# A change to a kernel

A Trainium2 kernel in raw Bass. Each change is traced through the code before it is run; then its result is given, and at the end why.

## The inputs

From the reference program:

~~~python
kernel_name = 'mk_adaln_d2_jaxref_r4_0eeb25'
~~~

The reference program's inputs, by name, type and shape:

~~~text
L0_attn_x: float32 [16, 1024, 256]
L0_attn_W_ret: float32 [256, 256]
L0_attn_b_ret: float32 [256]
L0_attn_ln1_scale: float32 [256]
L0_attn_ln1_bias: float32 [256]
L0_attn_W1: float32 [256, 1024]
L0_attn_b1: float32 [1024]
L0_attn_W2: float32 [1024, 256]
L0_attn_b2: float32 [256]
L0_attn_ln2_scale: float32 [256]
L0_attn_ln2_bias: float32 [256]
L0_ffn_norm_weight: float32 [256]
L0_ffn_router_weight: float32 [16, 256]
L0_ffn_router_bias: float32 [16]
L0_ffn_fc1_weight: float32 [16, 1024, 256]
L0_ffn_fc1_bias: float32 [16, 1024]
L0_ffn_fc2_weight: float32 [16, 256, 1024]
L0_ffn_fc2_bias: float32 [16, 256]
L0_c: float32 [16, 256]
L0_wmod: float32 [256, 1536]
L1_attn_W_pe: float32 [16, 62]
L1_attn_b_pe: float32 [62]
L1_attn_stt_energy: float32 [1, 16, 1, 31]
L1_attn_W_fc: float32 [256, 256]
L1_attn_gamma: float32 [256]
L1_attn_beta: float32 [256]
L1_ffn_W1: float32 [256, 1024]
L1_ffn_b1: float32 [1024]
L1_ffn_W2: float32 [1024, 256]
L1_ffn_b2: float32 [256]
L1_c: float32 [16, 256]
L1_wmod: float32 [256, 1536]
~~~

## The kernel

This version passes the check below. Parts that the changes do not touch are left out, as marked.

~~~python
from contextlib import ExitStack
import concourse.bass as bass
from concourse import mybir
F32 = mybir.dt.float32
F32R = mybir.dt.float32r
BF16 = mybir.dt.bfloat16
I32 = mybir.dt.int32
U32 = mybir.dt.uint32
ALU = mybir.AluOpType
ACT = mybir.ActivationFunctionType
AX_X = mybir.AxisListType.X
P = 128
BANK = 512
class Engine:
    def __init__(self, name, sem):
        self.name, self.sem, self.count, self.queue, self.reached = name, sem, 0, [], {}
    def wait(self, *tokens):
        for token in tokens:
            if token is None:
                continue
            if isinstance(token, list):
                self.wait(*token)
                continue
            sem, value, key = token
            if self.reached.get(key, 0) < value:
                self.reached[key] = value
                self.queue.append(lambda e, s=sem, v=value: e.wait_ge(s, v))
    def quiet(self, instruction, *tokens):
        self.wait(*tokens)
        self.queue.append(instruction)
    def do(self, instruction, *tokens):
        self.wait(*tokens)
        self.count += 1
        self.queue.append(lambda e: instruction(e).then_inc(self.sem, 1))
        return (self.sem, self.count, self.name)
# ... lines 36 to 38 left out
        for instruction in self.queue:
            instruction(e)
class Lane:
    def __init__(self, name, sem):
        self.name, self.sem, self.count = name, sem, 0
    def send(self, engine, instruction, *tokens):
        engine.wait(*tokens)
        self.count += 16
        engine.queue.append(lambda e: instruction(e).then_inc(self.sem, 16))
        return (self.sem, self.count, self.name)
# ... lines 49 to 55 left out
    def idle(self, i):
        return self.free[i % len(self.buffers)]
    def used(self, i, *tokens):
        self.free[i % len(self.buffers)] = list(tokens)
class Core:
    def __init__(self, nc, ctx):
        self.nc, self.ctx, self.lanes, self.names = nc, ctx, {}, {}
        self.pe, self.act, self.dve, self.pool, self.sp = (
            Engine(n, ctx.enter_context(nc.semaphore("done_" + n))) for n in ("pe", "act", "dve", "pool", "sp"))
        self.engines = [self.pe, self.act, self.dve, self.pool, self.sp]
        self.banks = Ring([ctx.enter_context(nc.psum_tensor(f"bank{i}", [P, BANK], F32)) for i in range(8)])
    def lane(self, name):
        if name not in self.lanes:
            self.lanes[name] = Lane(name, self.ctx.enter_context(self.nc.semaphore("dma_" + name)))
        return self.lanes[name]
    def tile(self, ctx, name, shape, dt=F32):
        self.names[name] = self.names.get(name, 0) + 1
        if self.names[name] > 1:
            name = f"{name}_v{self.names[name]}"
        return ctx.enter_context(self.nc.sbuf_tensor(name, shape, dt))
    def split_tile(self, ctx, name, shape):
        return Split(self.tile(ctx, name + "_high", shape, F32R), self.tile(ctx, name + "_low", shape, F32R))
    def split_ring(self, ctx, name, n, shape):
        return Ring([self.split_tile(ctx, f"{name}{i}", shape) for i in range(n)])
    def ring(self, ctx, name, n, shape, dt=F32):
        return Ring([self.tile(ctx, f"{name}{i}", shape, dt) for i in range(n)])
    def everyone_waits_for_everyone(self):
        ends = [e.last() for e in self.engines] + [lane.last() for lane in self.lanes.values()]
        for e in self.engines:
            e.wait(*[t for t in ends if t is not None])
def pipeline(count, schedule):
    for step in range(count + max(lag for _, lag in schedule)):
# ... lines 88 to 92 left out
def inverse_root(core, scratch, variance, eps, *tokens):
    dve = core.dve
    v, half, t, y = (scratch[:, i, :] for i in range(4))
# ... lines 96 to 104 left out
def statistics(core, stats, moments, source, n, eps, scratch, *tokens):
# ... lines 106 to 108 left out
    dve.wait(a)
# ... lines 110 to 112 left out
class Split:
# ... lines 114 to 117 left out
    def pairs(self, other):
        return [(self.low, other.high), (self.high, other.low), (self.high, other.high)]
def split(core, full, parts, subtractor, *tokens):
    high = core.act.do(lambda e: e.copy(parts.high, full), *tokens)
    return subtractor.do(lambda e: e.tensor_tensor(parts.low, full, parts.high, ALU.subtract), high)
def transpose_into(core, bank, columns, source, ident, wait, rows=P):
    for i in range(columns):
        core.pe.wait(*wait)
        wait = ()
        step = (lambda e, i=i: e.transpose(bank[:, i * rows:(i + 1) * rows], source(i), ident[0:rows, 0:rows]))
        token = core.pe.do(step) if i == columns - 1 else core.pe.quiet(step)
    return token
def build(nc, A, out, debug=None):
    B, S, D = A["L0_attn_x"].shape
    T = B * S
    F = A["L0_attn_W1"].shape[1]
    E = A["L0_ffn_router_weight"].shape[0]
    CAP = T // E
    KD, KF = D // P, F // P
    NM = 6 * D
    HEADS, KW = A["L1_attn_stt_energy"].shape[1], A["L1_attn_stt_energy"].shape[3]
    assert D == 2 * P and S == 1024 and CAP == 1024 and E == 16
    ctx = ExitStack()
    with ctx:
        core = Core(nc, ctx)
        pe, act, dve, pool, sp = core.engines
# ... lines 144 to 151 left out
        TILE_T = 96
        NT = -(-S // TILE_T)
        BAND_SIZE = 1568 * P
        assert BAND_SIZE >= (TILE_T + 1) * (P + 1) * HEADS
        band_dram = [nc.dram_tensor(f"bands{i}", [NT, BAND_SIZE], F32, kind="Internal").ap() for i in range(2)]
        ident = core.tile(ctx, "ident", [P, P])
        cols = core.tile(ctx, "mod_columns", [P, 12, B])
# ... lines 159 to 164 left out
        mlp_weights = ExitStack()
        split_w1, split_w2 = core.split_tile(mlp_weights, "w1", [P, KD, F]), core.split_tile(mlp_weights, "w2", [P, KF, D])
        SHIFT0, SCALE0, SHIFT1A, SCALE1A, SHIFT1B, SCALE1B = range(0, 12, 2)
        with ExitStack() as part:
            rows_sent = []
            mod = [core.tile(part, f"mod{l}", [B, NM]) for l in range(2)]
            for l in range(2):
# ... lines 172 to 175 left out
                lane = core.lane(f"cond{l}")
                lane.send(sp, lambda e, l=l, cT=cT: e.dma_start(cT[:, :, :], A[f"L{l}_cT"].rearrange("(k p) b -> p k b", p=P)))
                got = lane.send(sp, lambda e, l=l, wm=wm: e.dma_start(wm[:, :, :], A[f"L{l}_wmod"].rearrange("(k p) n -> p k n", p=P)))
# ... lines 179 to 182 left out
                for n in range(NM // BANK):
                    u = 3 * l + n
                    for k in range(KD):
                        step = (lambda e, u=u, n=n, k=k, sc=sc, wm=wm: e.matmul(
# ... lines 187 to 190 left out
            for name, parts, k in (("L0_attn_W1", split_w1, KD), ("L0_attn_W2", split_w2, KF)):
                full = core.tile(part, name, [P, k, A[name].shape[1]])
                got = core.lane(name).send(sp, lambda e, full=full, name=name: e.dma_start(full[:, :, :], A[name].rearrange("(k p) n -> p k n", p=P)))
# ... lines 194 to 210 left out
            for i, name in enumerate(["L0_attn_ln2_scale", "L0_attn_ln2_bias", "L1_attn_gamma", "L1_attn_beta", "L1_ffn_b2"]):
                got = core.lane("vectors").send(sp, lambda e, i=i, name=name: e.dma_start(
# ... lines 213 to 215 left out
            dve.wait(a, got)
# ... lines 217 to 228 left out
            for n, (l, i) in enumerate(blocks):
                for k in range(KD):
                    step = (lambda e, n=n, l=l, i=i, k=k: e.transpose(
# ... lines 232 to 236 left out
        g = dict(B=B, S=S, D=D, T=T, F=F, E=E, CAP=CAP, KD=KD, KF=KF, HEADS=HEADS, KW=KW, TILE_T=TILE_T, NT=NT, BAND_SIZE=BAND_SIZE,
                 ident=ident, cols=cols, zero=zero, zero_ready=zero_ready,
# ... lines 239 to 254 left out
def retention(core, A, g, w1, w2):
    pe, act, dve, pool, sp = core.engines
    banks, ident, cols = core.banks, g["ident"], g["cols"]
    B, S, D, T, F, E, KD, KF = (g[n] for n in ("B", "S", "D", "T", "F", "E", "KD", "KF"))
    GT = BANK
    C = GT // P
# ... lines 261 to 265 left out
    with ExitStack() as part:
        def tile(name, shape, dt=F32):
            return core.tile(part, name, shape, dt)
        def ring(name, n, shape):
            return core.ring(part, name, n, shape)
        w_ret = tile("w_ret", [P, KD, D])
        w_router = tile("w_router", [P, KD, E])
        ret_bias, ln1_scale, ln1_bias, b1 = (tile(n, [P, k]) for n, k in (("ret_bias", KD), ("ln1_scale", KD), ("ln1_bias", KD), ("b1", KF)))
        router_bias = tile("router_bias", [E, 1])
        b2_row, nw_row = tile("b2_row", [P, D]), tile("nw_row", [P, D])
        half, zeros = tile("half", [P, 1]), tile("zeros", [P, g["BAND_SIZE"] // P])
        x, rows = ring("x", 6, [P, C, D]), ring("rows", 2, [P, 4, D])
        xh, h1T, th, q, r = ring("xh", 1, [P, C, D]), ring("h1T", 1, [P, KD, GT]), ring("th", 1, [P, KD, GT]), ring("q", 2, [P, KD, GT]), ring("r", 1, [P, KD, GT])
        xh2, h_full, g_full = ring("xh2", 1, [P, C, D]), ring("h_full", 2, [P, GT]), ring("g_full", 4, [P, GT])
# ... lines 280 to 287 left out
        lane = core.lane("weights")
        for dst, src in ((w_ret[:, :, :], A["L0_attn_W_ret"].rearrange("(k p) n -> p k n", p=P)),
                         (w_router[:, :, :], A["L0_ffn_router_wT"].rearrange("(k p) n -> p k n", p=P)),
                         (ret_bias[:, :], A["L0_attn_b_ret_c"]), (ln1_scale[:, :], A["L0_attn_ln1_scale_c"]),
                         (ln1_bias[:, :], A["L0_attn_ln1_bias_c"]), (b1[:, :], A["L0_attn_b1_c"]),
                         (router_bias[:, :], A["L0_ffn_router_bias"].rearrange("(e a) -> e a", a=1)),
                         (b2_row[:, :], A["L0_attn_b2"].rearrange("(a d) -> a d", a=1).to_broadcast([P, D])),
# ... lines 295 to 300 left out
        got_x, got_rows, done = {}, {}, {}
        def load(i):
# ... lines 303 to 306 left out
            if i < 2 * g["NT"]:
                size = g["BAND_SIZE"] // P
# ... lines 309 to 314 left out
        def norm_in(i):
            y, a = statistics(core, stats, moments, lambda c: x[i][:, c, :], C, 1e-5, scratch, got_x[i])
            dve.wait(a, xh.idle(i))
# ... lines 318 to 327 left out
        def to_features(i, source, ready, write):
            for k, u in enumerate(next_pair()):
                t = transpose_into(core, banks[u], C, lambda c, k=k: source[:, c, k * P:(k + 1) * P], ident, [ready, banks.idle(u)])
                banks.used(u, write(k, banks[u], t))
            return t
        def modulate(i):
            b = i // PER
            def write(k, bank, t):
                a = act.do(lambda e: e.activation(h1T[i][:, k, :], bank[:, :], ACT.Identity,
                                                  scale=cols[:, g["SCALE0"] + k, b:b + 1], bias=cols[:, g["SHIFT0"] + k, b:b + 1]), t, h1T.idle(i))
# ... lines 338 to 365 left out
        def norm_mid(i):
            pairs = next_pair()
# ... lines 368 to 376 left out
            dve.wait(a, xh2.idle(i))
# ... lines 378 to 382 left out
        def affine_mid(i):
            def write(k, bank, t):
                n = KD * i + k
                a = act.do(lambda e: e.activation(h_full[n][:, :], bank[:, :], ACT.Identity,
                                                  scale=ln1_scale[:, k:k + 1], bias=ln1_bias[:, k:k + 1]), t, h_full.idle(n))
# ... lines 388 to 392 left out
        def take_apart(i, f):
            n = KF * i + f
            done["gT", i] = split(core, g_full[n][:, :], act_T[i][:, f, :], pool, done["g", n], act_T.idle(i))
            g_full.used(n, done["gT", i])
        def expand(i, fs):
            for f in fs:
                u, n = 4 + f % 2, KF * i + f
                for k in range(KD):
                    for j, (w, h) in enumerate(w1[:, k, f * P:(f + 1) * P].pairs(hT[i][:, k, :])):
                        m = pe.do(lambda e, w=w, h=h, u=u, first=k + j == 0, final=k == KD - 1 and j == 2: e.matmul(
                            banks[u][:, :], w, h, start=first, stop=final), done["hT", i], banks.idle(u))
                a = act.do(lambda e, f=f, u=u, n=n: e.activation(g_full[n][:, :], banks[u][:, :], ACT.Gelu_apprx_tanh, bias=b1[:, f:f + 1]),
                           m, g_full.idle(n))
                banks.used(u, a)
                done["g", n] = a
                if f > 0:
                    take_apart(i, f - 1)
            if f == KF - 1:
                take_apart(i, f)
        def contract(i, c):
            u = 6 + c % 2
            chunk = slice(c * P, (c + 1) * P)
            pe.wait(done["gT", i], banks.idle(u), ident_r_ready)
            for f in range(KF):
                for j, (x_, w) in enumerate(act_T[i][:, f, chunk].pairs(w2[:, f, :])):
                    pe.quiet(lambda e, x_=x_, w=w, first=f + j == 0: e.matmul(banks[u][:, 0:D], x_, w, start=first, stop=False))
            for k in range(KD):
                for j, x_ in enumerate((hT[i].low, hT[i].high)):
                    m = pe.do(lambda e, k=k, x_=x_, final=k == KD - 1 and j == 1: e.matmul(
                        banks[u][:, k * P:(k + 1) * P], x_[:, k, chunk], ident_r[:, :], start=False, stop=final))
            if c == C - 1:
                act_T.used(i, m)
                hT.used(i, m)
            a = act.do(lambda e: e.copy(v[i][:, c, :], banks[u][:, 0:D]), m, v.idle(i))
            banks.used(u, a)
            done["v", i] = a
        def bcast(b, row):
            return rows[b][:, row:row + 1, :].to_broadcast([P, C, D])
        def norm_out(i):
            a = dve.do(lambda e: e.tensor_tensor(v[i][:, :, :], v[i][:, :, :], b2_row[:, :].unsqueeze(1).to_broadcast([P, C, D]), ALU.add), done["v", i])
            y, a = statistics(core, stats, moments, lambda c: v[i][:, c, :], C, 1e-5, scratch, a)
            dve.wait(a)
# ... lines 435 to 444 left out
        def residual(i):
# ... lines 446 to 449 left out
            dve.wait(a, h2.idle(i))
# ... lines 451 to 467 left out
        def rms_norm(i):
            y, a = inverse_root(core, scratch, sumsq[i][:, :], 1e-5, done["sumsq", i])
            dve.wait(xn.idle(i))
            dve.wait(a)
# ... lines 472 to 503 left out
def find_threshold(core, part, L, block_ones, ready):
    pe, act, dve, pool, sp = core.engines
# ... lines 506 to 527 left out
def experts(core, A, g):
    pe, act, dve, pool, sp = core.engines
    banks, ident = core.banks, g["ident"]
    D, T, F, E, KD, KF, CAP = (g[n] for n in ("D", "T", "F", "E", "KD", "KF", "CAP"))
    G = P // E
# ... lines 533 to 536 left out
    HT = CAP // 2
    C = HT // P
    NI = 2 * E
    with ExitStack() as part:
        def tile(name, shape, dt=F32):
            return core.tile(part, name, shape, dt)
        def ring(name, n, shape, dt=F32):
            return core.ring(part, name, n, shape, dt)
# ... lines 545 to 547 left out
        b1 = tile("fc1_bias", [P, E, KF])
        L = tile("logits", [P, W])
# ... lines 550 to 554 left out
        xg_full, hidden_full = ring("xg_full", 2, [P, HT]), ring("hidden_full", 4, [P, HT])
        xgT, hidden = core.split_ring(part, "xgT", 1, [P, KD, HT]), core.split_ring(part, "hidden", 1, [P, KF, HT])
        w1_full, w2_full, b2_row = ring("fc1_full", 1, [P, KD, F]), ring("fc2_full", 1, [P, KF, D]), ring("fc2_bias", 2, [P, D])
        w1, w2 = core.split_ring(part, "fc1", 1, [P, KD, F]), core.split_ring(part, "fc2", 1, [P, KF, D])
# ... lines 559 to 562 left out
        parts = ring("id_parts", 2, [P, 2 * G])
        idx = ring("idx", 4, [P, G], U32)
        lane = core.lane("routing_in")
        for dst, src in ((L[:, :], g["logit_dram"].rearrange("e (g t) -> (e g) t", g=G)),
                         (block_ones[:, :], A["block_ones"]), (block_below[:, :], A["block_below"]), (f1[:, 0:P], A["iota_row"]),
                         (small[:, 0:1], A["iota_column"]), (f2[:, 0:P], A["chunk_ids"]),
                         (b1[:, :, :], A["L0_ffn_fc1_bias_c"].rearrange("p (e k) -> p e k", e=E))):
            ready = lane.send(sp, lambda e, dst=dst, src=src: e.dma_start(dst, src))
        done = {}
# ... lines 572 to 595 left out
        dve.wait(a)
# ... lines 597 to 673 left out
        def listing(i, piece):
# ... lines 675 to 677 left out
            for c in range(PC):
                for gr in range(G):
                    end = c == PC - 1 and gr == G - 1
                    step = (lambda e, c=c, gr=gr, first=opening and c == 0 and gr == 0, final=closing and end: e.matmul(
# ... lines 682 to 693 left out
        def fetch(i):
# ... lines 695 to 697 left out
            pool.wait(done["idx", x], xg.idle(i))
# ... lines 699 to 712 left out
        def fetch_gates(i):
            x, h = i // 2, i % 2
            pool.wait(done["gates"], gg.idle(i))
# ... lines 716 to 729 left out
        def take_apart(i, f):
            n = KF * i + f
            done["hidden", i] = split(core, hidden_full[n][:, :], hidden[i][:, f, :], dve, done["h", n], hidden.idle(i))
            hidden_full.used(n, done["hidden", i])
        def expand(i, fs):
            x = i // 2
            for f in fs:
                u, n = 4 + f % 2, KF * i + f
                for k in range(KD):
                    for j, (w, h) in enumerate(w1[x][:, k, f * P:(f + 1) * P].pairs(xgT[i][:, k, :])):
                        m = pe.do(lambda e, w=w, h=h, u=u, first=k + j == 0, final=k == KD - 1 and j == 2: e.matmul(
                            banks[u][:, :], w, h, start=first, stop=final), done["xgT", i], done["w1", x], banks.idle(u))
                a = act.do(lambda e, f=f, u=u, n=n: e.activation(hidden_full[n][:, :], banks[u][:, :], ACT.Gelu, bias=b1[:, x, f:f + 1]),
                           m, hidden_full.idle(n))
                banks.used(u, a)
                done["h", n] = a
                if f > 0:
                    take_apart(i, f - 1)
            if f == KF - 1:
                take_apart(i, f)
                xgT.used(i, m)
                w1.used(x, m)
        def contract(i, c):
            x, h = i // 2, i % 2
            u = 6 + c % 2
            chunk = slice(c * P, (c + 1) * P)
            pe.wait(done["hidden", i], done["w2", x], banks.idle(u))
            for f in range(KF):
                for j, (h_, w) in enumerate(hidden[i][:, f, chunk].pairs(w2[x][:, f, :])):
                    final = f == KF - 1 and j == 2
                    step = (lambda e, h_=h_, w=w, first=f + j == 0, final=final: e.matmul(banks[u][:, 0:D], h_, w, start=first, stop=final))
                    if final:
                        m = pe.do(step)
                    else:
                        pe.quiet(step)
            a = act.do(lambda e: e.activation(ys[i][:, c, :], banks[u][:, 0:D], ACT.Copy, scale=gg[i][:, c, x:x + 1]), m, done["gg", i], ys.idle(i))
            banks.used(u, a)
            if c == C - 1:
                hidden.used(i, m)
                w2.used(x, m)
                done["gated", i] = a
        def add_bias(i):
            x = i // 2
            dve.wait(done["gated", i], done["b2", x], done["gg", i])
            for c in range(C):
                a = dve.do(lambda e, c=c: e.scalar_tensor_tensor(out=ys[i][:, c, :], in0=b2_row[x][:, :], scalar=gg[i][:, c, x:x + 1],
                                                                 in1=ys[i][:, c, :], op0=ALU.mult, op1=ALU.add))
# ... lines 777 to 779 left out
        def scatter(i):
            x, h = i // 2, i % 2
            pool.wait(done["ys", i], done.get(("sc", 2 * x - 1)), done.get(("sc", 2 * x - 2)))
            for c in range(C):
                col = idx[x][:, h * C + c:h * C + c + 1]
                done["sc", i] = core.lane(f"sc{i % 4}").send(pool, lambda e, c=c, col=col: e.indirect_dma_start(
                    g["moe_dram"], bass.IndirectOffsetOnAxis(ap=col, axis=0), ys[i][:, c, :], None, compute_op=ALU.add))
            ys.used(i, done["sc", i])
            if h == 1:
                idx.used(x, done["sc", i], done["sc", i - 1])
        pipeline(NI, [
            (next_weights, 3), (fetch_gates, 3), (turn, 4),
            (part_of(listing, 3), 1), (fetch, 2), (part_of(contract, 0), 5), (part_of(take_w1, 0), 4), (part_of(mark, 0), 0),
            (part_of(contract, 1), 5), (part_of(take_w1, 1), 4), (part_of(mark, 1), 0), (part_of(contract, 2), 5),
            (part_of(listing, 0), 0), (part_of(mark, 2), 0), (part_of(contract, 3), 5), (part_of(listing, 1), 0), (add_bias, 5),
            (part_of(expand, (0, 1)), 4), (part_of(take_w2, 0), 4), (part_of(mark, 3), 0), (part_of(expand, (2,)), 4), (scatter, 5),
            (part_of(listing, 2), 0), (part_of(expand, (3, 4, 5)), 4), (part_of(take_w2, 1), 4), (part_of(expand, (6, 7)), 4),
        ])
        core.everyone_waits_for_everyone()
def layer_one(core, A, g):
    pe, act, dve, pool, sp = core.engines
    banks, ident, cols = core.banks, g["ident"], g["cols"]
    B, S, D, T, KD, H, KW, TT, NT = (g[n] for n in ("B", "S", "D", "T", "KD", "HEADS", "KW", "TILE_T", "NT"))
    F = A["L1_ffn_W1"].shape[1]
# ... lines 804 to 809 stand in the diff
    BC = 4
    x1_dram = g["x1_dram"].rearrange("(b c p) d -> b p c d", c=C, p=P)
    moe_dram = g["moe_dram"].rearrange("(b c p) d -> b p c d", c=C, p=P)
    out_dram = g["out"].rearrange("b (c p) d -> b c p d", p=P)
    with ExitStack() as part:
        def tile(name, shape, dt=F32):
# ... lines 816 to 831 stand in the diff
        o = ring("o", 2, [P, D])
        stats, moments, scratch = tile("l1_stats", [P, HC, 6]), tile("l1_moments", [P, HC, 2]), tile("l1_scratch", [P, 4, HC])
        small_bank, expand_bank, contract_bank = (Ring([banks[u] for u in us]) for us in ((0, 1, 2, 3), (4, 5), (6, 7)))
        uses = [0]
        def take():
            uses[0] += 1
            return uses[0]
# ... lines 839 to 852 stand in the diff
        done = {}
        def load(b, half):
            n = 2 * b + half
            cs = slice(half * HC, (half + 1) * HC)
            if half == 0:
                done["row_in", b] = core.lane("row_in").send(sp, lambda e: e.dma_start(
                    row_in[b][:, :], g["row1_dram"][b:b + 1, 0:D].to_broadcast([P, D])), row_in.idle(b))
            done["x1", n] = core.lane(f"l1_x{n % 7}").send(sp, lambda e: e.dma_start(x2[n][:, :, :], x1_dram[b][:, cs, :]), x2.idle(n))
            done["moe", n] = core.lane(f"l1_moe{n % 2}").send(sp, lambda e: e.dma_start(moe[n][:, :, :], moe_dram[b][:, cs, :]), moe.idle(n))
        def join(b, half):
            n = 2 * b + half
            bc = row_in[b][:, :].unsqueeze(1).to_broadcast([P, HC, D])
            done["gained", n] = pool.do(lambda e: e.tensor_tensor(moe[n][:, :, :], moe[n][:, :, :], bc, ALU.mult), done["moe", n], done["row_in", b])
            if half == 1:
                row_in.used(b, done["gained", n])
# ... lines 868 to 876 stand in the diff
            done["xh", n] = a
        def to_features(b, half, source, ready, target, scale, shift, free):
            for k in range(KD):
                u = take()
                t = transpose_into(core, small_bank[u], HC, lambda c, k=k: source[:, c, k * P:(k + 1) * P], ident, [ready, small_bank.idle(u)])
                a = act.do(lambda e, k=k, u=u: e.activation(target(k), small_bank[u][:, :], ACT.Identity, scale=cols[:, g[scale] + k, b:b + 1],
                                                            bias=cols[:, g[shift] + k, b:b + 1]), t, free)
                small_bank.used(u, a)
            return t, a
        def turn_in(b, half):
            n = 2 * b + half
            t, a = to_features(b, half, xh[n], done["xh", n], lambda k: h3T[b][:, k, half * BANK:(half + 1) * BANK], "SCALE1A", "SHIFT1A", h3T.idle(b))
            xh.used(n, t)
            done["h3T", b] = a
        def average(b, k):
            view = avgT[b][:, k, PAD:PAD + S]
            a = dve.do(lambda e: e.tensor_tensor_scan(view, h3T[b][:, k, :], g["zero"][:, 0:1].to_broadcast([P, S]), 0.0, ALU.add, ALU.add),
                       done["h3T", b], avgT.idle(b), weights)
            done["avgT", b] = dve.do(lambda e: e.tensor_tensor(view, view, per_count[:, :], ALU.mult), a)
        def kernel_product(b, c, j):
            n, u = b * C + c, take()
            m = pe.do(lambda e: e.matmul(small_bank[u][:, 0:2 * HJ * KW], avgT[b][:, j, PAD + c * P:PAD + (c + 1) * P],
                                         w_pe[:, :, :, :].rearrange("p a j k -> p (a j k)"), start=True, stop=True),
                      done["avgT", b], weights, small_bank.idle(u))
            a = dve.do(lambda e: e.tensor_tensor(
                pc[n][:, :, j * HJ:(j + 1) * HJ, :], small_bank[u][:, 0:2 * HJ * KW].rearrange("p (a j k) -> p a j k", a=2, j=HJ),
                pe_bias[:, :, :].unsqueeze(2).to_broadcast([P, 2, HJ, KW]), ALU.add), m, pc.idle(n))
            small_bank.used(u, a)
            done["pc", n] = a
        def gate(b, c):
            n = b * C + c
# ... lines 908 to 932 stand in the diff
                i, tt = t // TT, t % TT
                rows = min(TT - tt, (c + 1) * P - t)
                off = tt * row + (PAD - KW + 1) * H
                dst = g["band_dram"][b % 2][i:i + 1, off:off + rows * row].rearrange("a (n r) -> (a n) r", r=row)[:, 0:KW * H]
                src = w[n][t - c * P:t - c * P + rows, :, :].rearrange("p k h -> p (k h)")
                sent = core.lane(f"w{n % 2}").send(sp, lambda e, dst=dst, src=src: e.dma_start(dst, src), a, done.get(("band", b - 2, i)))
                t += rows
            w.used(n, sent)
            done["w", b, c] = sent
        def load_band(n):
            b, i = divmod(n, NT)
            if b == B:
                return
            chunks = range(i * TT // P, min(C - 1, (i * TT + TT - 1) // P) + 1)
            done["band", b, i] = core.lane(f"band{n % 2}").send(sp, lambda e: e.dma_start(
                band[n][:, :, :].rearrange("t s h -> t (s h)"), g["band_dram"][b % 2][i:i + 1, 0:TT * P * H].rearrange("a (t r) -> (a t) r", t=TT)),
                band.idle(n), *[done["w", b, c] for c in chunks])
        def band_turn(b, i, qs):
            n = b * NT + i
            for q in qs:
                u = take()
                for j in range(BC):
                    h = q * BC + j
                    step = lambda e, h=h, j=j, u=u: e.transpose(small_bank[u][:, j * TT:(j + 1) * TT], band[n][:, :, h], ident[0:TT, 0:TT])
                    if j < BC - 1:
                        pe.quiet(step, done["band", b, i], small_bank.idle(u))
                    else:
                        t = pe.do(step)
                a = act.do(lambda e, q=q, u=u: e.copy(bandT[n][:, q * BC:(q + 1) * BC, :].rearrange("p h t -> p (h t)"), small_bank[u][:, 0:BC * TT]),
# ... lines 962 to 967 left out
        def window_turn(b, i):
            n, u = b * NT + i, take()
            for k in range(KD):
                t = pe.do(lambda e, k=k: e.transpose(small_bank[u][:, k * P:(k + 1) * P], avgT[b][:, k, i * TT:i * TT + P], ident[:, :]),
                          small_bank.idle(u), pads_ready)
            if i == NT - 1:
                avgT.used(b, t)
            a = act.do(lambda e: e.copy(window[n][:, :], small_bank[u][:, 0:D]), t, window.idle(n))
            small_bank.used(u, a)
            done["window", n] = a
        def band_product(b, i):
            n, u = b * NT + i, take()
            for h in range(H):
                step = lambda e, h=h: e.matmul(small_bank[u][0:TT, h * HD:(h + 1) * HD], bandT[n][:, h, :], window[n][:, h * HD:(h + 1) * HD],
                                               start=True, stop=True)
                if h < H - 1:
                    pe.quiet(step, done["bandT", n], done["window", n], small_bank.idle(u))
                else:
                    m = pe.do(step)
            bandT.used(n, m)
            window.used(n, m)
            a = act.do(lambda e: e.copy(conv[n][:, :], small_bank[u][0:TT, 0:D]), m, conv.idle(n))
            small_bank.used(u, a)
            done["conv", n] = a
        def conv_turn(b, i):
            n, u = b * NT + i, take()
            size = min(TT, S - i * TT)
            for k in range(KD):
# ... lines 996 to 1009 stand in the diff
                                                  start=False, stop=k == KD - 1))
# ... lines 1011 to 1018 stand in the diff
                row_mid[b][:, :, :].rearrange("p a d -> p (a d)"), g["row1_dram"][b:b + 1, D:3 * D].to_broadcast([P, 2 * D])), row_mid.idle(b))
        def load_out_rows(b):
            done["row_out", b] = core.lane("row_out").send(sp, lambda e: e.dma_start(
                row_out[b][:, :, :].rearrange("p a d -> p (a d)"), g["row1_dram"][b:b + 1, 3 * D:5 * D].to_broadcast([P, 2 * D])), row_out.idle(b))
        def norm_mid_a(b, half):
            n = 2 * b + half
            y, a = statistics(core, stats, moments, lambda c: v[n][:, c, :], HC, 1e-6, scratch, done["v", n])
            dve.wait(a)
            for c in range(HC):
                a = dve.do(lambda e, c=c: e.tensor_scalar(v[n][:, c, :], v[n][:, c, :], moments[:, c, 0:1], y[:, c:c + 1], ALU.subtract, ALU.mult))
            bc = lambda r: row_mid[b][:, r:r + 1, :].to_broadcast([P, HC, D])
            pool.do(lambda e: e.tensor_tensor(x2[n][:, :, :], x2[n][:, :, :], bc(1), ALU.add), done["row_mid", b], done["xh", n])
            a = pool.do(lambda e: e.tensor_tensor(v[n][:, :, :], v[n][:, :, :], bc(0), ALU.mult), a)
            if half == 1:
                row_mid.used(b, a)
            done["mid", n] = a
        def norm_mid_b(b, half):
            n = 2 * b + half
            a = dve.do(lambda e: e.tensor_tensor(x2[n][:, :, :], x2[n][:, :, :], v[n][:, :, :], ALU.add), done["mid", n])
            y, a = statistics(core, stats, moments, lambda c: x2[n][:, c, :], HC, 1e-5, scratch, a)
            dve.wait(a)
            for c in range(HC):
                a = dve.do(lambda e, c=c: e.tensor_scalar(v[n][:, c, :], x2[n][:, c, :], moments[:, c, 0:1], y[:, c:c + 1], ALU.subtract, ALU.mult))
# ... lines 1042 to 1081 stand in the diff
            plan.append((place, len(plan), lambda b: stage(b, *args), lag))
        at(0.0, 3, load_out_rows)
        at(2.0, 2, load_rows)
        at(0.3, 0, load, 0)
        at(3.5, 0, join, 0)
        at(4.5, 0, norm_in, 0)
        at(6.9, 0, load, 1)
        at(8.5, 0, join, 1)
        at(10.0, 0, norm_in, 1)
        at(0.0, 1, turn_in, 0)
        at(0.15, 1, turn_in, 1)
        at(0.4, 1, average, 0)
        at(0.6, 1, average, 1)
        for c in range(C):
            start = 1.8 + 1.25 * c
            for j in range(KD):
                at(start + 0.4 * j, 1, kernel_product, c, j)
            at(start + 0.75, 1, gate, c)
            at(start + 1.05, 1, energies, c)
            at(start + 1.5, 1, exponentials, c)
            at(start + 2.0, 1, softmax, c)
        at(6.0, 1, lambda b: [load_band(n) for n in range(2)] if b == 0 else None)
        mixed = 0
        for i in range(NT):
            at(i + 0.1, 2, band_turn, i, (0, 1))
            at(i + 0.4, 2, window_turn, i)
            at(i + 0.6, 2, band_turn, i, (2, 3))
            at(i + 1.2, 2, band_product, i)
            at(i + 1.7, 2, conv_turn, i)
            while mixed < C and (mixed + 1) * P <= (i + 1) * TT:
                at(i + 2.05, 2, mix, mixed)
                mixed += 1
        while mixed < C:
            at(NT + 1.3, 2, mix, mixed)
# ... lines 1116 to 1132 stand in the diff
    return vector.reshape(-1, P).T
def kernel(**inputs):
    import numpy as np
    import concourse.bacc as bacc
    from concourse.bass_utils import run_bass_kernel_spmd
    x = {name: np.asarray(a) for name, a in inputs.items()}
    B, S, D = x["L0_attn_x"].shape
    E = x["L0_ffn_router_weight"].shape[0]
    keep = ["L0_attn_x", "L0_attn_W_ret", "L0_attn_W1", "L0_attn_W2", "L0_attn_b2", "L0_attn_ln2_scale", "L0_attn_ln2_bias",
            "L0_ffn_norm_weight", "L0_ffn_router_bias", "L0_ffn_router_weight", "L0_ffn_fc2_bias", "L0_wmod", "L1_wmod",
            "L1_attn_W_pe", "L1_attn_b_pe", "L1_attn_stt_energy", "L1_attn_gamma", "L1_attn_beta", "L1_ffn_W1", "L1_ffn_W2", "L1_ffn_b2"]
    arrays = {n: x[n] for n in keep}
    arrays["L0_cT"], arrays["L1_cT"] = x["L0_c"].T, x["L1_c"].T
    arrays["L0_ffn_router_wT"] = x["L0_ffn_router_weight"].T
    arrays["L0_ffn_fc1_wT"] = x["L0_ffn_fc1_weight"].transpose(0, 2, 1)
    arrays["L0_ffn_fc2_wT"] = x["L0_ffn_fc2_weight"].transpose(0, 2, 1)
    arrays["L1_attn_W_fcT"] = x["L1_attn_W_fc"].T
    for n in ("L0_attn_b_ret", "L0_attn_ln1_scale", "L0_attn_ln1_bias", "L0_attn_b1", "L0_ffn_fc1_bias", "L1_ffn_b1"):
        arrays[n + "_c"] = columns(x[n])
    p = np.arange(P)
    G = P // E
# ... lines 1154 to 1159 left out
    arrays["chunk_ids"] = np.tile((gr * (B * S // G // P) + c).astype(np.float32), (P, 1))
    arrays["per_count"] = (np.float32(1) / np.arange(1, S + 1, dtype=np.float32)).reshape(1, S)
    nc = bacc.Bacc("TRN2", target_bir_lowering=False, num_devices=1)
    feed, A = {}, {}
    for name, a in arrays.items():
        a = np.ascontiguousarray(a)
        feed[f"in_{name}"] = a
        A[name] = nc.dram_tensor(f"in_{name}", a.shape, mybir.dt.from_np(a.dtype), kind="ExternalInput").ap()
# ... lines 1168 to 1171 left out
~~~

## The check

Each version is built for the chip and then run in the instruction-level simulator with its race detector on. The run must end, and the outputs must be finite and agree with the reference within bounds. A version can fail by a data race, a semaphore race, a deadlock, NaN or inf, wrong values, a read of memory that it has not written, or a refusal by the build. The simulator fills memory that was never written with NaN and refuses most reads of bytes that still belong to an earlier tile. The race detector takes semaphore waits and drains, with what follows from them, as order. Queue order serves between TensorE's matmuls and transposes, except in the row-tile case below; on another engine it does not order a compute instruction's write after an earlier compute instruction's read, whatever the distance. It also counts as data races, when nothing orders them, two engines on one PSUM bank and 32-partition quadrant, reads included; two matmuls from different row tiles of one tiling mode into one bank and quadrant; and two Pool instructions in which different Q7 cores both read or both write the same 16 partitions, the cores being counted from each operand's start partition. A wait on an engine's compute instruction covers its earlier compute instructions. Most reads of SBUF or PSUM bytes last written under another tensor's name are refused, padding included.

## Change 1, to the kernel above

~~~diff
--- before.py
+++ after.py
@@ -804,6 +804,8 @@
     KF = F // P
     C = S // P
     HC = C // 2
+    QC = HC // 2
+    QT = QC * P
     HD = D // H
     PAD = P - TT
     HJ = P // HD
@@ -816,16 +818,21 @@
             return core.tile(part, name, shape, dt)
         def ring(name, n, shape):
             return core.ring(part, name, n, shape)
-        w_fc, w1, w2 = tile("w_fc", [P, KD, D]), tile("l1_w1", [P, KD, F]), tile("l1_w2", [P, KF, D])
+        w_fc = tile("w_fc", [P, KD, D])
+        w1, w2 = core.split_tile(part, "l1_w1", [P, KD, F]), core.split_tile(part, "l1_w2", [P, KF, D])
         w_pe = tile("w_pe", [P, 2, HJ, KW])
         pe_bias, energy = tile("pe_bias", [P, 2, KW]), tile("energy", [P, H, KW])
         b1, per_count = tile("l1_b1", [P, KF]), tile("per_count", [P, S])
-        x2, moe, xh, v = (ring(n, k, [P, HC, D]) for n, k in (("x2_", 7), ("moe", 2), ("l1_xh", 2), ("l1_v", 2)))
-        h4T, hidden = ring("h4T", 2, [P, KD, BANK]), ring("l1_hidden", 1, [P, KF, BANK])
+        x2, moe, v = (ring(n, k, [P, HC, D]) for n, k in (("x2_", 7), ("moe", 2), ("l1_v", 2)))
+        xh = moe
+        h4T, h_full = core.split_ring(part, "h4T", 1, [P, KD, BANK]), ring("l1_h_full", 1, [P, BANK])
+        hidden, hidden_full = core.split_ring(part, "l1_hidden", 1, [P, KF, QT]), ring("l1_hidden_full", 3, [P, QT])
         row_in, row_mid, row_out = ring("row_in", 1, [P, D]), ring("row_mid", 1, [P, 2, D]), ring("row_out", 1, [P, 2, D])
         h3T, avgT = ring("h3T", 2, [P, KD, S]), ring("avgT", 2, [P, KD, PAD + S + PAD])
-        convT = ring("convT", 1, [P, KD, S])
-        pc, e1, w = ring("pc", 2, [P, 2, H, KW]), ring("e1", 3, [P, H, KW]), ring("w", 2, [P, KW, H])
+        CIRCLE = 3 * P
+        assert CIRCLE == 4 * TT
+        convT = tile("convT", [P, KD, CIRCLE])
+        pc, w = ring("pc", 3, [P, 2, H, KW]), ring("w", 2, [P, KW, H])
         top, total = ring("top", 2, [P, H]), ring("total", 2, [P, H])
         band, bandT = ring("band", 2, [TT, P, H]), ring("bandT", 2, [P, H, TT])
         window, conv = ring("window", 2, [P, D]), ring("conv", 2, [TT, D])
@@ -839,14 +846,20 @@
         a = pool.do(lambda e: e.memset(w_pe[:, :, :, :], 0.0))
         lane = core.lane("l1_weights")
         loads = [(w_fc[:, :, :], A["L1_attn_W_fcT"].rearrange("(k p) n -> p k n", p=P)),
-                 (w1[:, :, :], A["L1_ffn_W1"].rearrange("(k p) n -> p k n", p=P)),
-                 (w2[:, :, :], A["L1_ffn_W2"].rearrange("(k p) n -> p k n", p=P)),
                  (pe_bias[:, :, :].rearrange("p a k -> p (a k)"), A["L1_attn_b_pe"].rearrange("(a d) -> a d", a=1).to_broadcast([P, 2 * KW])),
                  (energy[:, :, :].rearrange("p h k -> p (h k)"), A["L1_attn_stt_energy"].rearrange("a h b k -> (a b) (h k)").to_broadcast([P, H * KW])),
                  (b1[:, :], A["L1_ffn_b1_c"]), (per_count[:, :], A["per_count"].to_broadcast([P, S]))]
         loads += [(w_pe[j * HD:(j + 1) * HD, :, j, :], A["L1_attn_W_pe"].rearrange("d (a k) -> d a k", a=2)) for j in range(HJ)]
         for dst, src in loads:
             weights = lane.send(sp, lambda e, dst=dst, src=src: e.dma_start(dst, src), a)
+        w1_rows, w2_rows = (A[n].rearrange("(k p) n -> p k n", p=P) for n in ("L1_ffn_W1", "L1_ffn_W2"))
+        quarters = [(w1[:, k:k + 1, :], w1_rows[:, k:k + 1, :], F) for k in range(KD)]
+        quarters += [(w2[:, k:k + KF // 2, :], w2_rows[:, k:k + KF // 2, :], D) for k in (0, KF // 2)]
+        for n, (parts, src, width) in enumerate(quarters):
+            full = x2[n + 3][:, :, :].rearrange("p c d -> p (c d)").rearrange("p (k n) -> p k n", n=width)
+            got = core.lane(f"l1_mlp{n}").send(sp, lambda e, full=full, src=src: e.dma_start(full, src))
+            mlp_weights = split(core, full, parts, dve, got)
+            x2.used(n + 3, mlp_weights)
         for i in range(2):
             pool.quiet(lambda e, i=i: e.memset(avgT[i][:, :, 0:PAD], 0.0))
             pads_ready = pool.do(lambda e, i=i: e.memset(avgT[i][:, :, PAD + S:], 0.0))
@@ -868,9 +881,7 @@
         def norm_in(b, half):
             n = 2 * b + half
             a = dve.do(lambda e: e.tensor_tensor(x2[n][:, :, :], x2[n][:, :, :], moe[n][:, :, :], ALU.add), done["gained", n], done["x1", n])
-            moe.used(n, a)
             y, a = statistics(core, stats, moments, lambda c: x2[n][:, c, :], HC, 1e-5, scratch, a)
-            dve.wait(xh.idle(n))
             dve.wait(a)
             for c in range(HC):
                 a = dve.do(lambda e, c=c: e.tensor_scalar(xh[n][:, c, :], x2[n][:, c, :], moments[:, c, 0:1], y[:, c:c + 1], ALU.subtract, ALU.mult))
@@ -908,25 +919,25 @@
             done["gate", n] = act.do(lambda e: e.activation(pc[n][:, 1, :, :], pc[n][:, 1, :, :], ACT.Tanh, scale=0.5), done["pc", n])
         def energies(b, c):
             n = b * C + c
-            a = dve.do(lambda e: e.scalar_tensor_tensor(out=e1[n][:, :, :], in0=pc[n][:, 1, :, :], scalar=1.0, in1=pc[n][:, 0, :, :],
-                                                        op0=ALU.add, op1=ALU.mult), done["gate", n], e1.idle(n))
-            pc.used(n, a)
-            a = dve.do(lambda e: e.scalar_tensor_tensor(out=e1[n][:, :, :], in0=e1[n][:, :, :], scalar=0.5, in1=energy[:, :, :],
+            e1 = pc[n][:, 0, :, :]
+            a = dve.do(lambda e: e.scalar_tensor_tensor(out=e1, in0=pc[n][:, 1, :, :], scalar=1.0, in1=e1,
+                                                        op0=ALU.add, op1=ALU.mult), done["gate", n])
+            a = dve.do(lambda e: e.scalar_tensor_tensor(out=e1, in0=e1, scalar=0.5, in1=energy[:, :, :],
                                                         op0=ALU.mult, op1=ALU.add), a)
-            a = dve.do(lambda e: e.tensor_reduce(top[n][:, :], e1[n][:, :, :], AX_X, ALU.max), a, top.idle(n))
-            a = pool.do(lambda e: e.tensor_tensor(e1[n][:, :, :], e1[n][:, :, :], top[n][:, :].unsqueeze(2).to_broadcast([P, H, KW]), ALU.subtract), a)
+            a = dve.do(lambda e: e.tensor_reduce(top[n][:, :], e1, AX_X, ALU.max), a, top.idle(n))
+            a = pool.do(lambda e: e.tensor_tensor(e1, e1, top[n][:, :].unsqueeze(2).to_broadcast([P, H, KW]), ALU.subtract), a)
             top.used(n, a)
             done["energy", n] = a
         def exponentials(b, c):
             n = b * C + c
-            done["exp", n] = act.do(lambda e: e.activation(e1[n][:, :, :], e1[n][:, :, :], ACT.Exp), done["energy", n])
+            done["exp", n] = act.do(lambda e: e.activation(pc[n][:, 0, :, :], pc[n][:, 0, :, :], ACT.Exp), done["energy", n])
         def softmax(b, c):
             n = b * C + c
-            a = dve.do(lambda e: e.tensor_reduce(total[n][:, :], e1[n][:, :, :], AX_X, ALU.add), done["exp", n])
+            a = dve.do(lambda e: e.tensor_reduce(total[n][:, :], pc[n][:, 0, :, :], AX_X, ALU.add), done["exp", n])
             a = dve.do(lambda e: e.reciprocal(total[n][:, :], total[n][:, :]), a)
-            a = dve.do(lambda e: e.tensor_tensor(w[n][:, :, :].rearrange("p k h -> p h k"), e1[n][:, :, :],
+            a = dve.do(lambda e: e.tensor_tensor(w[n][:, :, :].rearrange("p k h -> p h k"), pc[n][:, 0, :, :],
                                                  total[n][:, :].unsqueeze(2).to_broadcast([P, H, KW]), ALU.mult), a, w.idle(n))
-            e1.used(n, a)
+            pc.used(n, a)
             row = (P + 1) * H
             t = c * P
             while t < (c + 1) * P:
@@ -996,14 +1007,16 @@
                 t = pe.do(lambda e, k=k: e.transpose(small_bank[u][:, k * TT:(k + 1) * TT], conv[n][:, k * P:(k + 1) * P], ident[0:TT, 0:TT]),
                           done["conv", n], small_bank.idle(u))
             conv.used(n, t)
-            a = act.do(lambda e: e.copy(convT[b][:, :, i * TT:i * TT + size],
-                                        small_bank[u][:, 0:KD * TT].rearrange("p (k t) -> p k t", k=KD)[:, :, 0:size]), t, convT.idle(b))
+            before = done.get(("mixed", b, ((i - 4) * TT + TT - 1) // P) if i >= 4 else ("mixed", b - 1, C - 1))
+            place = i * TT % CIRCLE
+            a = act.do(lambda e: e.copy(convT[:, :, place:place + size],
+                                        small_bank[u][:, 0:KD * TT].rearrange("p (k t) -> p k t", k=KD)[:, :, 0:size]), t, before)
             small_bank.used(u, a)
             done["convT", b] = a
         def mix(b, c):
             n, u = 2 * b + c // HC, take()
             for k in range(KD):
-                pe.quiet(lambda e, k=k: e.matmul(small_bank[u][:, 0:D], convT[b][:, k, c * P:(c + 1) * P], w_fc[:, k, :], start=k == 0, stop=False),
+                pe.quiet(lambda e, k=k: e.matmul(small_bank[u][:, 0:D], convT[:, k, c * P % CIRCLE:c * P % CIRCLE + P], w_fc[:, k, :], start=k == 0, stop=False),
                          done["convT", b], small_bank.idle(u))
             for k in range(KD):
                 m = pe.do(lambda e, k=k: e.matmul(small_bank[u][:, k * P:(k + 1) * P], h3T[b][:, k, c * P:(c + 1) * P], ident[:, :],
@@ -1011,8 +1024,8 @@
             a = act.do(lambda e: e.copy(v[n][:, c % HC, :], small_bank[u][:, 0:D]), m, v.idle(n))
             small_bank.used(u, a)
             done["v", n] = a
+            done["mixed", b, c] = m
             if c == C - 1:
-                convT.used(b, m)
                 h3T.used(b, m)
         def load_rows(b):
             done["row_mid", b] = core.lane("row_mid").send(sp, lambda e: e.dma_start(
@@ -1042,40 +1055,60 @@
             done["h4", n] = a
         def turn_mid(b, half):
             n = 2 * b + half
-            t, a = to_features(b, half, v[n], done["h4", n], lambda k: h4T[n][:, k, :], "SCALE1B", "SHIFT1B", h4T.idle(n))
+            for k in range(KD):
+                u, m = take(), KD * n + k
+                t = transpose_into(core, small_bank[u], HC, lambda c, k=k: v[n][:, c, k * P:(k + 1) * P], ident, [done["h4", n], small_bank.idle(u)])
+                a = act.do(lambda e, k=k, u=u, m=m: e.activation(h_full[m][:, :], small_bank[u][:, :], ACT.Identity, scale=cols[:, g["SCALE1B"] + k, b:b + 1],
+                                                                 bias=cols[:, g["SHIFT1B"] + k, b:b + 1]), t, h_full.idle(m))
+                small_bank.used(u, a)
+                a = split(core, h_full[m][:, :], h4T[n][:, k, :], dve, a, h4T.idle(n))
+                h_full.used(m, a)
             v.used(n, t)
             done["h4T", n] = a
-        def expand(b, half, f):
-            n, u = 2 * b + half, f
+        def take_apart(b, quarter, f):
+            q = 4 * b + quarter
+            n = KF * q + f
+            done["hidden", q] = split(core, hidden_full[n][:, :], hidden[q][:, f, :], pool, done["relu", n], hidden.idle(q))
+            hidden_full.used(n, done["hidden", q])
+        def expand(b, quarter, f):
+            q, h, u = 4 * b + quarter, 2 * b + quarter // 2, f
+            n = KF * q + f
+            tokens = slice(quarter % 2 * QT, (quarter % 2 + 1) * QT)
+            pe.wait(done["h4T", h], mlp_weights, expand_bank.idle(u))
             for k in range(KD):
-                m = pe.do(lambda e, k=k: e.matmul(expand_bank[u][:, :], w1[:, k, f * P:(f + 1) * P], h4T[n][:, k, :],
-                                                  start=k == 0, stop=k == KD - 1), done["h4T", n], expand_bank.idle(u))
-            a = act.do(lambda e: e.activation(hidden[n][:, f, :], expand_bank[u][:, :], ACT.Relu, bias=b1[:, f:f + 1]), m, hidden.idle(n))
+                for j, (w_, x_) in enumerate(w1[:, k, f * P:(f + 1) * P].pairs(h4T[h][:, k, tokens])):
+                    m = pe.do(lambda e, w_=w_, x_=x_, first=k + j == 0, final=k == KD - 1 and j == 2: e.matmul(
+                        expand_bank[u][:, 0:QT], w_, x_, start=first, stop=final))
+            a = act.do(lambda e: e.activation(hidden_full[n][:, :], expand_bank[u][:, 0:QT], ACT.Relu, bias=b1[:, f:f + 1]), m, hidden_full.idle(n))
             expand_bank.used(u, a)
-            done["hidden", n] = a
+            done["relu", n] = a
+            if f > 0:
+                take_apart(b, quarter, f - 1)
             if f == KF - 1:
-                h4T.used(n, m)
+                take_apart(b, quarter, f)
+                if quarter % 2 == 1:
+                    h4T.used(h, m)
         def row_gain(b, half):
             n = 2 * b + half
             bc = row_out[b][:, 1:2, :].to_broadcast([P, HC, D])
             done["x3", n] = pool.do(lambda e: e.tensor_tensor(x2[n][:, :, :], x2[n][:, :, :], bc, ALU.add), done["row_out", b], done["h4", n])
-        def contract(b, half, c):
-            n, u = 2 * b + half, c
+        def contract(b, quarter, c):
+            q, n, u = 4 * b + quarter, 2 * b + quarter // 2, c
+            place = quarter % 2 * QC + c
+            pe.wait(done["hidden", q], contract_bank.idle(u))
             for f in range(KF):
-                step = (lambda e, f=f: e.matmul(contract_bank[u][:, 0:D], hidden[n][:, f, c * P:(c + 1) * P], w2[:, f, :], start=f == 0, stop=f == KF - 1))
-                if f == KF - 1:
-                    m = pe.do(step)
-                else:
-                    pe.quiet(step, done["hidden", n], contract_bank.idle(u))
-            if c == HC - 1:
-                hidden.used(n, m)
+                for j, (x_, w_) in enumerate(hidden[q][:, f, c * P:(c + 1) * P].pairs(w2[:, f, :])):
+                    m = pe.do(lambda e, x_=x_, w_=w_, first=f + j == 0, final=f == KF - 1 and j == 2: e.matmul(
+                        contract_bank[u][:, 0:D], x_, w_, start=first, stop=final))
+            if c == QC - 1:
+                hidden.used(q, m)
             a = dve.do(lambda e: e.tensor_tensor(o[c][:, :], contract_bank[u][:, 0:D], row_out[b][:, 0, :], ALU.mult), m, done["row_out", b], o.idle(c))
             contract_bank.used(u, a)
-            a = dve.do(lambda e: e.tensor_tensor(o[c][:, :], o[c][:, :], x2[n][:, c, :], ALU.add), a, done["x3", n])
-            o.used(c, core.lane(f"out{c % 2}").send(sp, lambda e: e.dma_start(out_dram[b, half * HC + c], o[c][:, :]), a))
-            if c == HC - 1:
+            a = dve.do(lambda e: e.tensor_tensor(o[c][:, :], o[c][:, :], x2[n][:, place, :], ALU.add), a, done["x3", n])
+            o.used(c, core.lane(f"out{c % 2}").send(sp, lambda e: e.dma_start(out_dram[b, quarter * QC + c], o[c][:, :]), a))
+            if place == HC - 1:
                 x2.used(n, a)
-                if half == 1:
+                if quarter == 3:
                     row_out.used(b, a)
         plan = []
         def at(place, lag, stage, *args):
@@ -1116,17 +1149,18 @@
             mixed += 1
         at(7.4, 2, norm_mid_a, 0)
         at(8.8, 2, norm_mid_b, 0)
-        at(11.1, 2, turn_mid, 0)
+        at(11.7, 2, turn_mid, 0)
         at(0.2, 3, norm_mid_a, 1)
         at(1.7, 3, norm_mid_b, 1)
-        at(4.2, 3, turn_mid, 1)
+        at(5.1, 3, turn_mid, 1)
         at(0.9, 3, row_gain, 0)
         at(4.3, 3, row_gain, 1)
-        for half in range(2):
+        for quarter in range(4):
+            start = 3.25 * quarter + 0.2
             for f in range(KF):
-                at(6.4 * half + 0.4 * f + 0.25, 3, expand, half, f)
-            for c in range(HC):
-                at(6.4 * half + 3.45 + 0.8 * c, 3, contract, half, c)
+                at(start + 0.2 * f, 3, expand, quarter, f)
+            for c in range(QC):
+                at(start + 2.0 + 0.6 * c, 3, contract, quarter, c)
         pipeline(B, [(stage, lag) for _, _, stage, lag in sorted(plan, key=lambda z: z[:2])])
         core.everyone_waits_for_everyone()
 def columns(vector):
~~~

### Trace

1. The diff, in order.
   - Constants: QC and QT are added.
   - Tiles: w1/w2 become split pairs. The separate xh goes (`xh = moe`). h4T is a split ring of 1 with h_full; hidden is a split ring of 1, QT wide, with hidden_full of 3. convT becomes one 3·P circle. pc goes to 3 slots and e1 goes.
   - Weight loading: MLP weights are staged through x2 slots 3..6 on lanes `l1_mlp0..3`.
   - norm_in: two moe/xh lines are removed.
   - energies/exponentials/softmax work in place in `pc[n][:, 0]`.
   - conv_turn/mix: circular columns and `done["mixed", b, c]`.
   - turn_mid, take_apart, expand, contract: split operands, quarters of 256 tokens.
   - Schedule: new places.

2. Sizes. The asserts give D=256, S=1024, E=16, CAP=1024, so T=16384, B=16, KD=2, C=8, HC=4, QC=2, QT=256. band_turn takes q in 0..3 with BC=4, so H=16 and HJ=8. TT=96, NT=11, PAD=32. The bank bound `2 * HJ * KW` ≤ 512 gives KW ≤ 32. Staging needs 1024/F = 1, so F=1024 and KF=8; eight expands at 0.2 end at 1.4, before contract at 2.0, which fits. w2's pieces are 4·256=1024 too. The input shapes fix F=1024 and KW=31, under that bound.

3. Does it fit in SBUF? Bytes per partition at KW=32:
   - w_fc 2048, w1 16384, w2 16384: 34816.
   - w_pe 2048, pe_bias 256, energy 2048, b1 32, per_count 4096: 43296.
   - x2 28672, moe 8192, v 8192: 88352.
   - h4T 8192, h_full 2048, hidden 16384, hidden_full 3072: 118048.
   - rows 5120: 123168. h3T 16384, avgT 17408: 156960.
   - convT 3072, pc 12288, w 4096, top and total 256: 176672.
   - band 16384, bandT 12288: 205344. window and conv 4096, o 2048: 211488. Statistics tiles 192: 211680.
   - ident 512, cols 12·16·4=768: 212960.

   The Trainium skill's SBUF page gives 224 KiB active less 16 KiB of descriptor scratch, about 208 KiB = 212992. At KW=32 that leaves no sure room for `zero`, whose width and any companions are in left-out lines. A `[P, 1]` zero fits at KW=31; at KW=32 even that is in doubt. Each KW below 32 frees over 640 bytes. Nothing printed exceeds the limit; this stays the main uncertainty.

4. Staging through x2. The DMA writes x2[3..6]; split's ACT copy waits `got`, the DVE subtract waits `high`, and `x2.used(n + 3, mlp_weights)` stores the DVE token. The later `load` for n=3..6 passes `x2.idle(n)` and waits it. The bytes are under the x2 name throughout. Each lane carries one transfer, so no increments mix. The last DVE token covers the earlier subtracts, each of which followed its own ACT copy, so `pe.wait(..., mlp_weights, ...)` covers all four quarters.

5. Does `xh = moe` lose a wait? moe[n] is filled by DMA, multiplied by Pool (`gained`), and read by the DVE add, which waits gained. norm_in then overwrites it after `dve.wait(a)` on the statistics chain, later on DVE than the add. The next DMA into the slot waits `moe.idle`, now set by `xh.used(n, t)`. load(b,0) at step b, place 0.3 follows turn_in(b-1,0) at 0.0; load(b,1) at 6.9 follows 0.15. The removed `dve.wait(xh.idle(n))` is subsumed by the DMA's wait, so the WAR closes.

6. In-place energies. kernel_product writes both halves with DVE; gate on ACT waits `done["pc", n]`; the first energies op waits gate, which orders the earlier DVE writes. The second op and the reduce wait `a`; Pool's subtract waits the reduce; Exp waits Pool; softmax waits Exp. `pc.used(n, a)` is now the last softmax op. Reuse by chunk c+3 is traced 3.75 after chunk c starts, softmax only 2.0 after. Across batches the step is later. The token exists and is waited through `pc.idle(n)`.

7. convT circle. The question is whether `done.get` ever returns None where it matters. For i=4..10 it names chunks 0,1,2,2,3,4,5, each the last chunk touching tile i-4. Mixes are traced at 3.05, 4.05, 5.05, 7.05, 8.05, 9.05, 11.05, 12.05 for c=0..7. conv_turn 4 is at 5.7, 5 at 6.7, 6 at 7.7, 8 at 9.7, 9 at 10.7, 10 at 11.7, all after their chunk. For i<4, chunk 7 of b-1 belongs to the previous step; None occurs only at b=0, where nothing was read. Places: i=10 writes 192..255; chunk 7 reads 896%384=128..255, made by i=9 and i=10. Mix waits the newest convT token of its batch, i=10 for chunk 7. The quiet matmuls precede `m` on PE, so `m` covers their reads.

8. turn_mid. h_full has one slot: the second activation waits the DVE subtract, which followed the ACT copy. h4T's high copy waits `h4T.idle(n)`, and the low write follows it. Freeing is at odd quarters, f=7: place 3.45+1.4=4.85, then turn_mid half 1 at 5.1; place 9.95+1.4=11.35, then turn_mid half 0 at 11.7. So the moved places are needed and sufficient. The final DVE token covers both k halves for PE.

9. expand. Banks 4 and 5 alternate by f and `expand_bank.idle(u)` is the ACT token of two uses back. hidden_full slot n waits take_apart n-3, traced already since take_apart f-1 runs within expand f. The first quarter entry, f=0, waits f=5 of the quarter before. Hidden is single: contract q ends at start+2.6, next expand at start+3.25. Pool's subtract reads and writes SBUF only, all operands from partition 0, so Pool cores keep to their own partitions and no PSUM operand arises. Output 256 fp32 is within a bank.

10. contract. Chunk index `quarter * QC + c` runs 0..7, `place` runs 0..3 per half. `x2.used` fires at place 3: half 0 at 6.05, before load(b+3,1) at 6.9, its 7-slot reuse; half 1 at 12.55, before the next step's 0.3. row_gain precedes at 0.9 and 4.3. o and its lanes wait the prior send through `o.idle(c)`. row_out is freed at quarter 3 after the last reads.

11. Deadlock. Every token waited on is traced earlier and each queue runs in trace order, so no cycle forms. Operands: F32R splits are written by ACT, DVE and Pool, and stationary slices are 128 wide with moving 256.

12. Weighing. No race, stale read or value fault follows from the printed lines. The riskiest new access is the circular convT overwrite, closed by `before = done.get(...)`. The remaining doubt is the allocation, close to 208 KiB by this sum with left-out tiles unseen. The forecast is a pass, with a space refusal as the likely alternative.

Verdict before the run: it passes the check (chance of passing: 76 in 100).

### Result

The version passed the check.

## Why change 1 passed

A near version failed with a data race:

~~~text
RaceCondition: Single-core race (core 0)
WRITE(h4T0_high) without proper synchronization with prior op READ(h4T0_high) which is PE instruction #14157, but this WRITE is only synchronized with PE instructions through #14141.
Prior Instruction I-15462 :  PE Matmult out=[dt.float32@bank5_set:[[512, 128], [1, 256]]] in=[dt.float32r@h4T0_high_set+256:[[1024, 128], [1, 256]], dt.float32r@l1_w1_high_set+640:[[2048, 128], [1, 128]]] start_tensor_calc=False stop_tensor_calc=False tile_size=(128, 128) tile_position=(0, 0)  update:S[done_pe]++1
[cut]
~~~

From that version to this one:

~~~diff
--- before.py
+++ after.py
@@ -1150,8 +1150,8 @@
         at(7.4, 2, norm_mid_a, 0)
         at(8.8, 2, norm_mid_b, 0)
-        at(11.1, 2, turn_mid, 0)
+        at(11.7, 2, turn_mid, 0)
         at(0.2, 3, norm_mid_a, 1)
         at(1.7, 3, norm_mid_b, 1)
-        at(4.2, 3, turn_mid, 1)
+        at(5.1, 3, turn_mid, 1)
         at(0.9, 3, row_gain, 0)
         at(4.3, 3, row_gain, 1)
~~~

`h4T` is now a ring of one slot. `split(core, h_full[m][:, :], h4T[n][:, k, :], dve, a, h4T.idle(n))` overwrites bytes that `expand` reads on PE. `h4T.idle(n)` returns whatever `h4T.used(h, m)` stored last when the line is traced, so `turn_mid` must be traced after `expand` f=7 of the odd quarter.

Quarter 1 starts at 3.45 and its f=7 is traced at 4.85, before 5.1. Quarter 3 starts at 9.95 and its f=7 is traced at 11.35, before 11.7. The token is then the last matmul, and a wait on an engine's compute instruction covers its earlier compute instructions.

The near version's places, 4.2 and 11.1, come before those. Its message fits the first: `bank5` with `l1_w1_high_set+640` is f=5, and `h4T0_high_set+256` is an odd quarter with k=0. Quarter 1 traces that matmul at 4.45, after 4.2. Quarter 3 traces f=5 at 10.95, before 11.1, where the transposes' token would cover it. So the reported write is likely half 1's high copy, synchronized through #14141 against a read at #14157. The place 11.1 would leave f=6 and f=7 uncovered, not run alone. The deciding rule, that a write must wait for earlier reads on another engine, is the message's; the stale token comes from the code.

On a chip. No chip run of this version is shown, and a pass in the simulator leaves that open.

The trace in hindsight. Step 8 decided it: it computed 4.85 against 5.1 and 11.35 against 11.7, and called the moved places "needed and sufficient", which the near version's failure supports. Step 12 named the convT overwrite as the riskiest access, while the near failure lay in h4T; step 8 had closed that one. The recount of sizes, convT chunks, mix places, x2 reuse and quarter times agrees with the code. Step 3 rested on KW=32 and on the unprinted width of `zero`; the pass shows that the build found space, and does not show how many bytes remain. The run also leaves steps 4, 5, 6, 7, 9 and 10 without a reported race.

To carry over. When a ring is cut to one slot and its free token is recorded while the schedule is traced, check that each overwriting stage is traced after the last reader's `used` call, for every half and across the batch boundary.
